# A change to a kernel

A Trainium2 kernel in raw Bass. Each change is traced through the code before it is run; then its result is given, and at the end why.

## The inputs

The reference program's inputs, by name, type and shape:

~~~text
L0_attn_x: float32 [2, 1024, 128]
L0_attn_Wq: float32 [128, 128]
L0_attn_bq: float32 [128]
L0_attn_Wk: float32 [128, 128]
L0_attn_bk: float32 [128]
L0_attn_Wv: float32 [128, 128]
L0_attn_bv: float32 [128]
L0_ffn_router_w: float32 [8, 128]
L0_ffn_w1: float32 [8, 128, 512]
L0_ffn_b1: float32 [8, 512]
L0_ffn_w2: float32 [8, 512, 128]
L0_ffn_b2: float32 [8, 128]
L0_c: float32 [2, 128]
L0_wmod: float32 [128, 768]
L1_attn_Wq: float32 [128, 1024]
L1_attn_Wk: float32 [128, 1024]
L1_attn_Wv: float32 [128, 1024]
L1_attn_Wo: float32 [1024, 128]
L1_attn_rel_emb: float32 [32, 16]
L1_ffn_wi: float32 [512, 128]
L1_ffn_bi: float32 [512]
L1_ffn_wo: float32 [128, 512]
L1_ffn_bo: float32 [128]
L1_ffn_lora_A: float32 [8, 16, 128]
L1_ffn_lora_B: float32 [8, 512, 16]
L1_ffn_gate_w: float32 [8, 128]
L1_ffn_gate_b: float32 [8]
L1_c: float32 [2, 128]
L1_wmod: float32 [128, 768]
~~~

## The kernel

This version passes the check below. Parts that the changes do not touch are left out, as marked.

~~~python
from contextlib import ExitStack
import numpy as np
import concourse.bass as bass
from concourse import mybir
F32 = mybir.dt.float32
F32R = mybir.dt.float32r
BF16 = mybir.dt.bfloat16
U32 = mybir.dt.uint32
ALU = mybir.AluOpType
ACT = mybir.ActivationFunctionType
AX = mybir.AxisListType
P = 128
B, S, D = 2, 1024, 128
TB = S // P
NT = B * TB
E = 8
F = 512
FC = F // P
N = B * S
CAP = -(-3 * N // (2 * E))
CT = CAP // P
H, DK = 16, 64
PAIRS = H // 2
R = 16
BUCKETS = 32
EPS = 1e-5
# ... lines 27 to 30 left out
CK = 512
UNITS = PAIRS * B
TILES = UNITS * TB
# ... lines 34 to 48 left out
def build(nc, rel_hot, L0_attn_x, L0_attn_Wq, L0_attn_bq, L0_attn_Wk, L0_attn_bk, L0_attn_Wv, L0_attn_bv,
# ... lines 50 to 53 left out
    with ExitStack() as ctx:
# ... lines 55 to 59 left out
        slots_in = nc.dram_tensor("slots_in", (E * CAP + N, D), F32, kind="Internal").ap()
# ... lines 61 to 63 left out
        h_high = sb("h_high", [P, N], F32R)
        h_low = sb("h_low", [P, N], F32R)
        h_parts = (h_high, h_low)
        with nc.sbuf_tensor("arena", [P, 8 * N], F32) as arena:
# ... lines 68 to 72 left out
        hT = sb("hT", [P, N])
        ident = sb("ident", [P, P])
        mod = sb("mod", [P, 2, B, 4, D])
        modc = sb("modc", [P, 2, 4, B])
        bst = sb("bst", [P, NT, 6])
        mv = sb("mv", [P, NT, 2])
# ... lines 79 to 97 left out
        st = sb("st", [P, 8, NT])
# ... lines 99 to 103 left out
        slotT = part(arena, 8192, E * CAP)
        slot_rows = part(arena, 11264, E * CAP).rearrange("p (t d) -> p t d", t=E * CT)
        wmod = [part(arena, 14336, 768), part(arena, 15104, 768)]
        siluT = part(arena, 15872, 4)
        before = part(arena, 15876, 64).bitcast(BF16)
# ... lines 109 to 131 left out
        tmp1, tmp2 = tmp[:, 0:NT, :], tmp[:, NT:2 * NT, :]
        gates = mod[:, :, :, 0:4:3, :].rearrange("p l b m d -> p (l b) m d")
# ... lines 134 to 143 left out
        zero_rows = part(arena, 11264, E * CAP)
        SC = [ps("SC0", 2 * 512), ps("SC1", 2 * 512)]
        PTW = ps("PT", 2 * 512)
        PT = [PTW[:, 0:512], PTW[:, 512:1024]]
        CX = ps("CX", 512)
        MI = ps("MI", 512)
        CX0 = [CX[:, 0:P], MI[:, 0:P]]
        four = [PT[0], PT[1], CX[:, :], MI[:, :]]
        four_sc = [SC[0][:, 0:512], SC[0][:, 512:1024], SC[1][:, 0:512], SC[1][:, 512:1024]]
        sems = {}
        def ev(name):
            if name not in sems:
                sems[name] = ctx.enter_context(nc.semaphore("s_" + name))
            return sems[name]
        C_B1, C_BQ, C_BK, C_BI, C_C, C_RW, C_GW, NROWS = 0, 32, 33, 34, 38, 42, 50, 58
        WI, LA, WO, LB = 0, 4, 5, 9
        def bc_rows(ap, n):
            return ap.unsqueeze(2).to_broadcast([ap.shape[0], ap.shape[1], n])
        def bc_tiles(ap, n):
# ... lines 163 to 168 stand in the diff
        def out_of(f):
            mine = [g for g in range(f + 1) if (fills0[g][0] == "v") == (fills0[f][0] == "v")]
            return ("v0_out" if fills0[f][0] == "v" else "qk0_out"), len(mine)
        def load_strips(sp, p):
            sp.dma_start(strips[:, p % 2, :, :],
                         bass.AP(bias_vec, p * (2 * VEC), [[1, P], [VEC, 2], [1, STRIP]])).then_inc(ev("strips%d" % (p % 2)), 16)
        def load_weights(sp, p):
# ... lines 176 to 198 stand in the diff
                    act.wait_ge(ev("pv_done"), 4 * (u - 1))
                act.copy(V1[:, u % 2, 4 * q:4 * q + 4, :].rearrange("p t d -> p (t d)"), chunk_bank(u, c)).then_inc(ev("high_out"), 1)
                return
            sign = -1.0 if kind == "q" else 1.0
            if u == 0:
                act.mul(qk[0][:, 0 if kind == "q" else 2, q * CK:(q + 1) * CK], chunk_bank(u, c), sign).then_inc(ev("high_out"), 1)
                return
            if 4 * u + c >= 6:
# ... lines 207 to 213 stand in the diff
            dve.wait_ge(ev("high_out"), 6 * u + c + 1)
            dve.scalar_tensor_tensor(out=qk[u % 2][:, k + 1, q * CK:(q + 1) * CK], in0=chunk_bank(u, c),
                                     scalar=-1.0 if kind == "q" else 1.0,
# ... lines 217 to 223 stand in the diff
            at = slice(q * CK, (q + 1) * CK)
            pool.wait_ge(ev("high_out"), 6 * u + c + 1)
            if u >= 2:
                pool.wait_ge(ev("scores"), 2 * TB * (u - 1))
            pool.tensor_copy(qk[u % 2][:, k, at], raw_qk[:, c % 2, :]).then_inc(ev("qk_high"), 1)
            pool.wait_ge(ev("qk_high"), 4 * (u - 1) + c + 1)
# ... lines 230 to 236 stand in the diff
            bank = chunk_bank(u, c)
            if u == 0:
# ... lines 239 to 245 stand in the diff
                if n >= 5:
                    pe.wait_ge(ev("woB_out"), (n - 5) // 2 + 1)
            if kind == "v":
                for t in range(4):
                    ins = pe.matmul(bank[:, t * P:(t + 1) * P], hT[:, b * S + (4 * q + t) * P:b * S + (4 * q + t + 1) * P], wpair[:, p % 2, 2, :], start=True, stop=True)
            else:
                for n, (hp, wp) in enumerate(((0, 0), (1, 0), (0, 1))):
                    rhs = h_parts[hp][:, b * S + q * CK:b * S + (q + 1) * CK]
                    if kind == "q":
                        rhs = bass.AP(h_parts[hp], b * S + S - 1 - q * CK, [[N, P], [-1, CK]])
                    ins = pe.matmul(bank, wsplit[:, p % 2, wp, "qk".index(kind), :], rhs, start=(n == 0), stop=(n == 2))
# ... lines 257 to 266 stand in the diff
                for m, (qp, kp) in enumerate(((0, 2), (0, 3), (1, 2))):
                    for hd in range(2):
                        mine = slice(hd * DK, hd * DK + DK)
# ... lines 270 to 273 left out
        def pe_turn(pe, n, hd):
            if n == 0 and hd == 0:
                pe.wait_ge(ev("high_out"), 6)
# ... lines 277 to 282 left out
            for t in range(TB):
                for r in range(2):
                    mine = slice(r * DK, r * DK + DK)
                    ins = pe.transpose(PT[r][:, t * DK:(t + 1) * DK], soft[mine, n % RING, hd, t * P:(t + 1) * P],
                                       ident[mine, mine])
                    if t == TB - 1:
                        ins.then_inc(ev("ptA_full" if hd == 0 else "ptB_full"), 1)
        def pe_values(pe, g, half):
            if half == 0:
# ... lines 292 to 297 left out
            for t in range(4 * half, 4 * half + 4):
# ... lines 299 to 303 left out
        def pe_wo(pe, g):
# ... lines 305 to 309 left out
            pe.wait_ge(ev("high_out"), chunks_until(n))
            if turns_until(n):
                pe.wait_ge(ev("wT_ready"), turns_until(n))
            for t in range(2):
                for hd in range(2):
                    mine = slice(hd * DK, hd * DK + DK)
                    dst = CX[:, (2 + t) * P:(3 + t) * P] if hd == 0 else MI[:, t * P:(t + 1) * P]
# ... lines 317 to 320 left out
        def pe_weights(pe, j):
            n = (UNITS - 1) * TB + turn_slots[j]
            if j == 0:
                pe.wait_ge(ev("ld_ffn"), 16 * 9)
                pe.wait_ge(ev("high_out"), 6 * UNITS)
# ... lines 326 to 331 left out
        def pe_slot(pe, n):
            if n + 2 < TILES:
                pe_scores(pe, n + 2)
            if 0 <= n < TILES:
                pe_turn(pe, n, 0)
            what, a, c = middle(n)
            if what == "chunk":
                pe_chunk(pe, a, c)
            elif what == "turn":
                pe_weights(pe, a)
            if 2 <= n < TILES + 2:
                pe_values(pe, (n - 2) // 2, n % 2)
            if 0 <= n < TILES:
                pe_turn(pe, n, 1)
            if n >= 4 and n % 2 == 0:
                pe_wo(pe, (n - 4) // 2)
        def turned_in(hd):
            return PTW[:, :].rearrange("p (r t q) -> p r t q", r=2, t=TB)
        def turned_out(n, hd):
            dst = PTs[:, n // 2 % 2, hd, :, (n % 2) * P:(n % 2 + 1) * P]
            return dst.rearrange("p t (r q) -> p r t q", r=2)
        def act_turned(act, n):
# ... lines 354 to 356 left out
            act.copy(turned_out(n, 0), turned_in(0)).then_inc(ev("ptA_out"), 1)
# ... lines 358 to 364 left out
        def act_slot(act, n):
# ... lines 366 to 372 left out
            elif what == "turn":
                act.wait_ge(ev("ffn_turned"), a + 1)
                w = min(4, 13 - 4 * a)
                act.copy(wT[:, 4 * a:4 * a + w, :].rearrange("p w d -> p (w d)"), MI[:, 0:w * P]).then_inc(ev("wT_ready"), 1)
            if n + 2 < TILES:
                act_exp(act, n + 2, 1)
            if n >= 3 and n % 2 == 1:
# ... lines 380 to 384 left out
                act.copy(ctxs[:, g % 4, :], CX[:, 0:2 * P]).then_inc(ev("ctx_out"), 1)
        def dve_biased(dve, n, hd):
# ... lines 387 to 389 left out
            if n % (B * TB) == 0:
                dve.wait_ge(ev("strips%d" % (u // B % 2)), 16 * (u // B // 2 + 1))
            if n >= RING:
                dve.wait_ge(ev("ptA_full" if hd == 0 else "ptB_full"), 2 * (n - RING) + 2)
            dve.tensor_tensor_reduce(soft[:, n % RING, hd, :], SC[hd][:, :], strips[:, u // B % 2, hd, i * P:i * P + S], 1.0, 3.4e38,
                                     ALU.add, ALU.min, nmax[:, j:j + 1]).then_inc(ev("nmax_done"), 1)
# ... lines 396 to 400 left out
        def dve_wo(dve, g):
# ... lines 402 to 404 left out
            for hd, bank in ((1, MI[:, 0:2 * P]), (0, CX[:, 2 * P:4 * P])):
                dve.wait_ge(ev("woA_full" if hd == 0 else "woB_full"), g + 1)
                dve.tensor_tensor(wo_out[:, g % 2, hd, :, :], bank.rearrange("p (t d) -> p t d", d=D),
                                  bc_rows(rinv[:, hd, 2 * g % 8:2 * g % 8 + 2], D),
                                  ALU.mult).then_inc(ev("woA_out" if hd == 0 else "woB_out"), 1)
        def dve_slot(dve, n):
            if n >= 5 and n % 2 == 1:
                dve_wo(dve, (n - 5) // 2)
            if n + 2 < TILES:
                dve_biased(dve, n + 2, 0)
                dve_biased(dve, n + 2, 1)
            if n >= 4 and n % 2 == 0:
                g = (n - 4) // 2
                dve.wait_ge(ev("exp_done"), 4 * g + 4)
                if g >= 4:
                    dve.wait_ge(ev("woA_out"), g - 3)
                dve.reciprocal(rinv[:, :, 2 * g % 8:2 * g % 8 + 2], rsum[:, :, 2 * g % 8:2 * g % 8 + 2]).then_inc(ev("rinv_done"), 1)
            if 0 <= n < TILES:
                dve_turned(dve, n)
        def pool_add(pool, g):
# ... lines 425 to 427 left out
            pool.tensor_tensor(x[:, t0:t0 + 2, :], x[:, t0:t0 + 2, :], wo_out[:, g % 2, 1, :, :], ALU.add).then_inc(ev("x_half"), 1)
            pool.wait_ge(ev("x_half"), g + 1)
            pool.wait_ge(ev("woA_out"), g + 1)
            pool.tensor_tensor(x[:, t0:t0 + 2, :], x[:, t0:t0 + 2, :], wo_out[:, g % 2, 0, :, :], ALU.add).then_inc(ev("x_added"), 1)
        def pool_split(pool, p):
# ... lines 433 to 435 left out
            pool.tensor_tensor(wsplit[:, p % 2, 1, :, :], wpair[:, p % 2, 0:2, :], wsplit[:, p % 2, 0, :, :].bitcast(F32),
                               ALU.subtract).then_inc(ev("w_split"), 1)
# ... lines 438 to 447 left out
        def _(sp):
# ... lines 449 to 456 left out
            for b in range(B):
                sp.dma_start(x[:, tiles(b), :], L0_attn_x[b].rearrange("(t p) d -> p t d", p=P)).then_inc(ev("ld_x%d" % b), 16)
# ... lines 459 to 469 left out
            sp.dma_start(slots_in[0:E * CAP, :].rearrange("(p r) d -> p (r d)", p=P), zero_rows).then_inc(ev("slots_zeroed"), 16)
# ... lines 471 to 474 left out
            sp.dma_start(woall[:, :, :], L1_attn_Wo.rearrange("(a p) d -> p a d", p=P)).then_inc(ev("ld_wo"), 16)
            sp.wait_ge(ev("pv0"), NT)
            sp.wait_ge(ev("scores0"), NT)
# ... lines 478 to 487 stand in the diff
                             slot_rows[:, e * CT:(e + 1) * CT, :]).then_inc(ev("slots_stored"), 16)
            for p in range(1, PAIRS):
                if p >= 2:
                    sp.wait_ge(ev("proj_full"), 12 * (p - 1))
                load_weights(sp, p)
                sp.wait_ge(ev("nmax_done"), 2 * B * TB * p)
# ... lines 494 to 511 left out
        def _(pool):
            steps = [0]
            def link(ins):
                steps[0] += 1
                ins.then_inc(ev("pool_step"), 1)
                pool.wait_ge(ev("pool_step"), steps[0])
            link(pool.memset(ident[:, :], 0.0))
# ... lines 519 to 530 left out
            pool.iota(iota_n, [[P, NT]], base=E * CAP, channel_multiplier=1,
                      allow_small_or_imprecise_dtypes=True).then_inc(ev("consts"), 1)
            pool.iota(iota_c, [[CAP, E]], base=0, channel_multiplier=0,
# ... lines 534 to 537 left out
            for b in range(B):
                pool.tensor_tensor(wog[:, b, :, :], woall[:, :, :], bc_tiles(mod[:, 1, b, 0, :], PAIRS), ALU.mult).then_inc(ev("wog_ready"), 1)
            for b in range(B):
                pool.wait_ge(ev("h_ready"), 4 + 2 * b + 2)
                link(pool.tensor_tensor(tmp2[:, tiles(b), :], h[:, tiles(b), :], bc_tiles(mod[:, 0, b, 2, :], TB), ALU.mult))
                link(pool.tensor_tensor(tmp2[:, tiles(b), :], tmp2[:, tiles(b), :], bc_tiles(mod[:, 0, b, 1, :], TB), ALU.add))
            pool.wait_ge(ev("slots_zeroed"), 16)
            pool.wait_ge(ev("slot_numbers"), 1)
            for t in range(NT):
                pool.indirect_dma_start(slots_in, bass.IndirectOffsetOnAxis(ap=slot_s[:, t:t + 1], axis=0),
                                        tmp2[:, t, :], None).then_inc(ev("scattered"), 16)
            pool_split(pool, 0)
            pool.wait_ge(ev("slots_stored"), 16 * E)
# ... lines 551 to 557 stand in the diff
            for n in range(-2, TILES + 4):
                pool_slot(pool, n)
            pool.wait_ge(ev("wT_ready"), 4)
            for w, at in enumerate((WI, LB)):
                full = wT[:, at:at + FC, :].rearrange("p c d -> p (c d)")
                link(pool.tensor_copy(w_parts[:, w, 0, :], full))
                pool.tensor_tensor(w_parts[:, w, 1, :], full, w_parts[:, w, 0, :].bitcast(F32),
                                   ALU.subtract).then_inc(ev("ffn_w_split"), 1)
            for k in range(4):
                pool.wait_ge(ev("hT_ready"), 12 + k + 1)
                at = slice(k * 512, (k + 1) * 512)
                link(pool.tensor_copy(h_ffn[0][:, at], hT[:, at]))
                pool.tensor_tensor(h_ffn[1][:, at], hT[:, at], h_ffn[0][:, at].bitcast(F32),
                                   ALU.subtract).then_inc(ev("ffn_h_split"), 1)
        @block.scalar
        def _(act):
            act.wait_ge(ev("rows_turned"), 1)
            act.copy(cols[:, 0:NROWS], MI[:, 0:NROWS]).then_inc(ev("cols_ready"), 1)
            act.wait_ge(ev("cols_ready"), 1)
            act.activation(siluT, cols[:, C_C:C_C + 4], ACT.Exp, scale=-1.0).then_inc(ev("silu_exp"), 1)
            act.wait_ge(ev("w0_turned"), 1)
# ... lines 579 to 596 stand in the diff
                        act.wait_ge(ev("hT_ready"), 4 * n + k + 1)
                        at = slice(reversed_block(k) * 512, (reversed_block(k) + 1) * 512)
                        act.copy(h_high[:, at], hT[:, at]).then_inc(ev("h_high"), 1)
            norm_roots(0)
            for k in range(4):
                act.wait_ge(ev("mod_full"), k + 1)
                act.copy(mod[:, k // 2, k % 2, :, :].rearrange("p m d -> p (m d)"), four_sc[k]).then_inc(ev("mod_copied"), 1)
            norm_out(0)
            for k in range(4):
                act.wait_ge(ev("vec_full"), k + 1)
                act.mul(vec_sb[:, k * 512:(k + 1) * 512], four[k][0:H, :], -1.0).then_inc(ev("vec_ready"), 1)
            act.wait_ge(ev("gates_ready"), 1)
            n_qk = 0
            for f, (kind, b, half) in enumerate(fills0):
                if kind == "v":
                    continue
                act.wait_ge(ev("proj0_full"), f + 1)
                dst, col = (q0T, C_BQ) if kind == "q" else (k0T, C_BK)
                act.activation(dst[:, b * S + half * 512:b * S + half * 512 + 512], four[f % 4], ACT.Identity,
                               bias=cols[:, col:col + 1]).then_inc(ev("qk0_out"), 1)
                n_qk += 1
            for i in range(NT + 2):
# ... lines 619 to 625 left out
                if i >= 2:
# ... lines 627 to 631 left out
                    act.copy(tmp[:, (j % 4) * TB:(j % 4) * TB + m, :].rearrange("p k q -> p (k q)"),
                             PT[0][:, 0:m * P]).then_inc(ev("pt0A_out"), 1)
            for b in range(B):
                norm_roots(1, (b,))
# ... lines 636 to 644 stand in the diff
                    if e >= 2:
# ... lines 646 to 660 stand in the diff
            norm_roots(3, (1,))
            norm_out(3, (1,))
            act.wait_ge(ev("logits_shifted"), 2)
            act.activation(rt[:, 1, :, :], rt[:, 0, :, :], ACT.Exp).then_inc(ev("router_exp"), 1)
            for k in range(4):
# ... lines 666 to 668 left out
                act.copy(lowrank[0], MI[:, :]).then_inc(ev("low_ready"), 1)
                for j in range(2):
                    for c in range(FC):
# ... lines 672 to 675 left out
                        act.activation(act_r[:, j, c, :], four_sc[n % 4], ACT.Relu,
                                       bias=cols[:, C_BI + c:C_BI + c + 1]).then_inc(ev("relu_out"), 1)
        @block.vector
        def _(dve):
            steps = [0]
            def link(ins):
                steps[0] += 1
                ins.then_inc(ev("dve_step"), 1)
                dve.wait_ge(ev("dve_step"), steps[0])
            tt, ts, red = dve.tensor_tensor, dve.tensor_scalar, dve.tensor_reduce
            dve.wait_ge(ev("silu_exp"), 1)
            link(ts(siluT, siluT, 1.0, None, ALU.add))
            link(dve.reciprocal(siluT, siluT))
            tt(siluT, siluT, cols[:, C_C:C_C + 4], ALU.mult).then_inc(ev("silu_ready"), 1)
            def norm_variance(n, b):
                for t in range(b * TB, b * TB + TB):
                    ins = dve.bn_aggr(mv[:, t, :], bst[:, t, :])
                link(ins)
                ts(st[:, 2, tiles(b)], mv[:, tiles(b), 1], EPS, None, ALU.add).then_inc(ev("var_ready"), 1)
            def norm_stats(n, batches=(0, 1)):
                for b in batches:
                    if n == 0:
                        dve.wait_ge(ev("ld_x%d" % b), 16)
                    if n == 3:
                        dve.wait_ge(ev("x_added"), GROUPS - 4 + 4 * b)
                    for t in range(b * TB, b * TB + TB):
# ... lines 702 to 721 stand in the diff
            view = MI[:, 64:64 + 16].rearrange("p (l m b) -> p l m b", l=2, m=4)
            dve.tensor_copy(modc[:, :, 0:4:2, :], view[:, :, 0:4:2, :]).then_inc(ev("modc_ready"), 1)
            ts(modc[:, :, 1:4:2, :], view[:, :, 1:4:2, :], 1.0, None, ALU.add).then_inc(ev("modc_ready"), 1)
            dve.wait_ge(ev("mod_copied"), 4)
            ts(g_pos, gates, 0.0, None, ALU.is_ge)
            ts(g_up, gates, 0.25, None, ALU.max)
            link(ts(g_down, gates, -0.25, None, ALU.min))
            link(tt(g_up, g_up, g_down, ALU.subtract))
            link(tt(g_up, g_up, g_pos, ALU.mult))
            link(tt(gates, g_up, g_down, ALU.add))
            ts(mod[:, 0, :, 2, :], mod[:, 0, :, 2, :], 1.0, None, ALU.add).then_inc(ev("gates_ready"), 1)
            dve.wait_ge(ev("gates_ready"), 1)
            dve.wait_ge(ev("ld_bv"), 16)
            for f, (kind, b, half) in enumerate(fills0):
                if kind != "v":
                    continue
                dve.wait_ge(ev("proj0_full"), f + 1)
                t0 = b * TB + 4 * half
                tt(v0[:, t0:t0 + 4, :], four[f % 4].rearrange("p (t d) -> p t d", d=D), bc_tiles(bvb, 4),
                   ALU.add).then_inc(ev("v0_out"), 1)
            dve.wait_ge(ev("consts"), 8)
            for i in range(NT + 4):
                if i < NT:
                    w = (i % TB + 1) * P
                    dve.wait_ge(ev("scores0"), i + 1)
                    link(tt(SC[i % 2][:, w - P:w], SC[i % 2][:, w - P:w], causal, ALU.add))
                    link(red(st[:, 6, i:i + 1], SC[i % 2][:, 0:w], AX.X, ALU.max))
                    ts(nmax[:, i % 4:i % 4 + 1], st[:, 6, i:i + 1], -QK_SCALE, None, ALU.mult).then_inc(ev("nmax0"), 1)
# ... lines 750 to 773 left out
            def router_probs(n):
                lg = MI[:, 0:NT * E].rearrange("p (t e) -> p t e", e=E)
                dve.wait_ge(ev("logits_full"), n + 1)
                if n == 1:
                    dve.wait_ge(ev("ld_ffn"), 16 * 9)
                    link(tt(rt[:, 0, :, :], lg, bc_tiles(gbb, NT), ALU.add))
                else:
                    link(dve.tensor_copy(rt[:, 0, :, :], lg))
                link(red(st[:, 7, :], rt[:, 0, :, :], AX.X, ALU.max))
                tt(rt[:, 0, :, :], rt[:, 0, :, :], bc_rows(st[:, 7, :], E), ALU.subtract).then_inc(ev("logits_shifted"), 1)
                dve.wait_ge(ev("router_exp"), n + 1)
                link(red(st[:, 6, :], rt[:, 1, :, :], AX.X, ALU.add))
                link(dve.reciprocal(st[:, 6, :], st[:, 6, :]))
                link(tt(rt[:, 0, :, :], rt[:, 1, :, :], bc_rows(st[:, 6, :], E), ALU.mult))
            def first_max(best, hot):
                link(red(best, rt[:, 0, :, :], AX.X, ALU.max))
                link(tt(rt[:, 1, :, :], rt[:, 0, :, :], bc_rows(best, E), ALU.is_equal))
                link(tt(rt[:, 1, :, :], rt[:, 1, :, :], bc_tiles(iota8, NT), ALU.mult))
                link(red(st[:, 6, :], rt[:, 1, :, :], AX.X, ALU.min))
                link(tt(hot, bc_tiles(iota8, NT), bc_rows(st[:, 6, :], E), ALU.is_equal))
            router_probs(0)
            first_max(st[:, 7, :], rt[:, 2, :, :])
            dve.tensor_copy(hot1b[:, 1:, :], rt[:, 2, :, :]).then_inc(ev("hot_ready"), 1)
            link(tt(rt[:, 3, :, :], rt[:, 2, :, :], bc_tiles(iota_c, NT), ALU.mult))
            link(red(st[:, 5, :], rt[:, 3, :, :], AX.X, ALU.add))
            dve.wait_ge(ev("ranks_full"), 1)
            link(tt(rt[:, 3, :, :], rt[:, 2, :, :], MI[:, P:2 * P].rearrange("p (t e) -> p t e", e=E), ALU.mult))
            link(red(st[:, 4, :], rt[:, 3, :, :], AX.X, ALU.add))
            link(ts(st[:, 3, :], st[:, 4, :], float(CAP), None, ALU.is_lt))
            link(tt(st[:, 7, :], st[:, 7, :], st[:, 3, :], ALU.mult))
            link(tt(st[:, 6, :], st[:, 4, :], st[:, 5, :], ALU.add))
            link(tt(st[:, 6, :], st[:, 6, :], iota_n, ALU.subtract))
            link(tt(st[:, 6, :], st[:, 6, :], st[:, 3, :], ALU.mult))
# ... lines 807 to 843 stand in the diff
                    norm_rows(3, (0,))
            norm_stats(3, (1,))
            norm_rows(3, (1,))
            router_probs(1)
            first_max(st[:, 7, :], rt[:, 2, :, :])
            link(dve.scalar_tensor_tensor(out=rt[:, 0, :, :], in0=rt[:, 2, :, :], scalar=-2.0, in1=rt[:, 0, :, :],
                                          op0=ALU.mult, op1=ALU.add))
            first_max(st[:, 5, :], rt[:, 3, :, :])
            link(tt(rt[:, 3, :, :], rt[:, 3, :, :], rt[:, 2, :, :], ALU.subtract))
            ts(st[:, 4, :], st[:, 5, :], 1.0, None, ALU.mult).then_inc(ev("hot2_ready"), 1)
            dve.wait_ge(ev("hot2_ready"), 1)
            link(tt(st[:, 7, :], st[:, 7, :], st[:, 5, :], ALU.add))
            def write_out(k):
                dve.wait_ge(ev("y_full"), k + 1)
                y = h[:, 4 * k:4 * k + 4, :]
                dve.scalar_tensor_tensor(out=y, in0=bc_tiles(bob, 4), scalar=2.0,
                                         in1=CX[:, :].rearrange("p (t d) -> p t d", d=D), op0=ALU.mult, op1=ALU.add).then_inc(ev("y_out"), 1)
                dve.wait_ge(ev("y_out"), k + 1)
                for t in range(4):
                    ins = dve.scalar_tensor_tensor(out=y[:, t, :], in0=y[:, t, :], scalar=st[:, 7, 4 * k + t:4 * k + t + 1],
                                                   in1=mod[:, 1, k // 2, 3, :], op0=ALU.mult, op1=ALU.mult)
                link(ins)
                tt(x[:, 4 * k:4 * k + 4, :], x[:, 4 * k:4 * k + 4, :], y, ALU.add).then_inc(ev("y_ready"), 1)
# ... lines 867 to 871 left out
            for k in range(4):
                dve.wait_ge(ev("low_ready"), k + 1)
                tt(lowrank[1], MI[:, :], lowrank[0].bitcast(F32), ALU.subtract).then_inc(ev("low_split"), 1)
                dve.wait_ge(ev("low_split"), k + 1)
                for j in range(2):
# ... lines 877 to 880 left out
                    tt(masked[:, j, 1, :], PT[j][:, :], lowrank[1].bitcast(F32), ALU.mult).then_inc(ev("masked"), 1)
# ... lines 882 to 885 left out
                for c in range(FC):
                    dve.wait_ge(ev("relu_out"), 8 * k + FC + c + 1)
                    tt(act_r[:, 0, c, :], act_r[:, 0, c, :], act_r[:, 1, c, :], ALU.add).then_inc(ev("hidden_sum"), 1)
            write_out(3)
        @block.tensor
        def _(pe):
            mm = pe.matmul
            def keep_clock(bank, n):
                for _ in range(n):
                    mm(bank[:, 0:P], ident[:, :], ident[:, :], start=True, stop=True)
            pe.wait_ge(ev("consts"), 8)
            pe.wait_ge(ev("ld_rows"), 16 * 8)
            pe.transpose(MI[:, 0:NROWS], rows[0:NROWS, :], ident[0:NROWS, 0:NROWS]).then_inc(ev("rows_turned"), 1)
            keep_clock(four[0], 12)
            pe.wait_ge(ev("ld_w0"), 48)
            for n in range(3):
                ins = pe.transpose(SC[0][:, n * P:(n + 1) * P], w0raw[:, n, :], ident[:, :])
            ins.then_inc(ev("w0_turned"), 1)
            pe.wait_ge(ev("w0T_ready"), 1)
            keep_clock(four[0], 5)
# ... lines 906 to 908 left out
            for k in range(4):
                mm(four_sc[k], siluT[:, k:k + 1].to_broadcast([P, P]), wmod[k // 2][:, 2 * D:6 * D],
                   start=True, stop=True).then_inc(ev("mod_full"), 1)
            for layer in range(2):
                for n, m in enumerate((0, 1, 3, 4)):
                    at = 64 + layer * 8 + n * 2
# ... lines 915 to 928 stand in the diff
            pe.wait_ge(ev("ld_rel"), 32)
            pe.wait_ge(ev("modc_ready"), 2)
            for k in range(4):
                mm(four[k][0:H, :], rel_sb, hot_sb[:, k * 512:(k + 1) * 512], start=True, stop=True).then_inc(ev("vec_full"), 1)
            pe.wait_ge(ev("vec_ready"), 4)
            for f, (kind, b, half) in enumerate(fills0):
# ... lines 935 to 937 left out
                pe.wait_ge(ev("hT_ready"), 2 * b + half + 1)
                at = b * S + half * 512
                if kind == "v":
                    for t in range(4):
                        ins = mm(four[f % 4][:, t * P:(t + 1) * P], hT[:, at + t * P:at + (t + 1) * P], w0T[:, 2, :],
                                 start=True, stop=True)
                else:
                    ins = mm(four[f % 4], w0T[:, "qk".index(kind), :], hT[:, at:at + 512], start=True, stop=True)
# ... lines 946 to 948 left out
            for i in range(NT + 3):
# ... lines 950 to 977 left out
                if i >= 3:
                    j = i - 3
                    pe.wait_ge(ev("pt0A_out"), j + 1)
                    nB = sum(1 for a in range(j + 1) if a % TB >= 4)
# ... lines 982 to 990 left out
            keep_clock(four_sc[3], 14)
            def logits(n, col, batches=(0, 1)):
                keep_clock(four[0], 4)
                pe.wait_ge(ev("hT_ready"), 4 * (2 * n + 1) + 2 * batches[-1] + 2)
                for t in range(batches[0] * TB, batches[-1] * TB + TB):
                    ins = mm(MI[:, t * E:(t + 1) * E], hT[:, t * P:(t + 1) * P], cols[:, col:col + E], start=True, stop=True)
                if batches[-1] == 1:
                    ins.then_inc(ev("logits_full"), 1)
            for b in range(B):
                norm(1, (b,))
                logits(0, C_RW, (b,))
            pe.wait_ge(ev("hot_ready"), 1)
            for t in range(NT):
                mm(MI[:, P + t * E:2 * P], ones, hot1b[:, t:t + 1, :].to_broadcast([P, NT - t, E]),
                   start=(t == 0), stop=False, skip_group_check=True)
            ins = mm(MI[:, P:2 * P], before, hot1b[:, 1:, :].rearrange("p t e -> p (t e)"), start=False, stop=True,
                     skip_group_check=True)
# ... lines 1008 to 1034 stand in the diff
                    if d >= 2:
                        pe.wait_ge(ev("expert_out"), d - 1)
                    for t in range(CT):
                        for c in range(FC):
                            ins = mm(PT[d % 2][:, t * P:(t + 1) * P], gelu[:, d % 2, c, t * P:(t + 1) * P], w2[:, d, c, :],
# ... lines 1040 to 1055 stand in the diff
                pe.wait_ge(ev("x_added"), GROUPS)
                logits(1, C_GW, (b,))
            def base(k):
                pe.wait_ge(ev("ffn_h_split"), k + 1)
                for c in range(FC):
                    if k >= 1:
                        pe.wait_ge(ev("relu_out"), 8 * k - 3 + c)
                    for n, (wp, hp) in enumerate(passes):
                        mm(four_sc[c], w_parts[:, 0, wp, c * P:(c + 1) * P], h_ffn[hp][:, k * 512:(k + 1) * 512],
# ... lines 1065 to 1068 left out
            def choices(k):
                if k >= 1:
                    pe.wait_ge(ev("low_split"), k)
                mm(MI[:, :], wT[:, LA, :], hT[:, k * 512:(k + 1) * 512], start=True, stop=True).then_inc(ev("low_full"), 1)
                for j in range(2):
                    if k == 0 and j == 0:
                        keep_clock(CX, 10)
# ... lines 1076 to 1078 left out
                    for t in range(4):
                        ins = pe.transpose(PT[j][:, t * P:(t + 1) * P], hot_wide[:, j, t, :], ident[:, :])
# ... lines 1081 to 1124 left out
~~~

## The check

Each version is built for the chip and then run in the instruction-level simulator with its race detector on. The run must end, and the outputs must be finite and agree with the reference within bounds. A version can fail by a data race, a semaphore race, a deadlock, NaN or inf, wrong values, a read of memory that it has not written, or a refusal by the build. The simulator fills memory that was never written with NaN and refuses most reads of bytes that still belong to an earlier tile.

## Change 1, to the kernel above

~~~diff
--- before.py
+++ after.py
@@ -163,6 +163,10 @@
             return ap.unsqueeze(1).to_broadcast([ap.shape[0], n, ap.shape[1]])
         def reversed_block(k):
             return 2 * (k // 2) + 1 - k % 2
+        def quarter(k):
+            return slice(4 * k, 4 * k + 4)
+        def batches_until(n, b):
+            return 2 * n + b + (1 if (n, b) < (2, 0) else 0)
         def tiles(b):
             return slice(b * TB, (b + 1) * TB)
         fills0 = [(kind, b, half) for b in range(B) for kind in "qkv" for half in range(2)]
@@ -176,23 +180,31 @@
             for n, w in enumerate((L1_attn_Wq, L1_attn_Wk, L1_attn_Wv)):
                 sp.dma_start(wpair[:, p % 2, n, :], w[:, bass.ts(p, P)]).then_inc(ev("ld_pair"), 16)
         chunks = [("q", 0), ("k", 0), ("q", 1), ("k", 1), ("v", 0), ("v", 1)]
+        first_chunks = [("q", 0), ("k", 1), ("v", 1), ("k", 0), ("q", 1), ("v", 0)]
         chunk_slots = (0, 1, 2, 3, 5, 7)
+        second_slots = (1, 2, 3, 4, 5, 7)
+        def slots_of(u):
+            return second_slots if u == 1 else chunk_slots
+        def chunk_of(u, c):
+            return (first_chunks if u == 0 else chunks)[c]
         turn_slots = (0, 1, 3, 5)
         def middle(n):
             u, i = n // TB, n % TB
-            if 0 <= u < UNITS - 1 and i in chunk_slots:
-                return "chunk", u + 1, chunk_slots.index(i)
+            if 0 <= u < UNITS - 1 and i in slots_of(u + 1):
+                return "chunk", u + 1, slots_of(u + 1).index(i)
             if u == UNITS - 1 and i in turn_slots:
                 return "turn", turn_slots.index(i), 0
             return "none", 0, 0
         def chunks_until(n):
-            return 6 * min(n // TB + 1, UNITS) + (sum(1 for i in chunk_slots if i <= n % TB) if n // TB < UNITS - 1 else 0)
+            return 6 * min(n // TB + 1, UNITS) + (sum(1 for i in slots_of(n // TB + 1) if i <= n % TB) if n // TB < UNITS - 1 else 0)
         def turns_until(n):
             return sum(1 for i in turn_slots if (UNITS - 1) * TB + i <= n)
+        def rows_bank(n, k):
+            return (CX, MI)[k - 2][:, :] if n == 2 and k >= 2 else four_sc[k]
         def chunk_bank(u, c):
             return four[c % 4] if u == 0 else MI[:, :]
         def act_chunk(act, u, c):
-            kind, q = chunks[c]
+            kind, q = chunk_of(u, c)
             act.wait_ge(ev("proj_full"), 6 * u + c + 1)
             if kind == "v":
                 if u >= 2:
@@ -207,7 +219,7 @@
                 act.wait_ge(ev("low_out"), 4 * u + c - 1)
             act.mul(raw_qk[:, c % 2, :], chunk_bank(u, c), sign).then_inc(ev("high_out"), 1)
         def dve_chunk(dve, u, c):
-            kind, q = chunks[c]
+            kind, q = chunk_of(u, c)
             if kind == "v":
                 return
             k = 0 if kind == "q" else 2
@@ -217,7 +229,7 @@
                                      in1=qk[u % 2][:, k, q * CK:(q + 1) * CK].bitcast(F32),
                                      op0=ALU.mult, op1=ALU.subtract).then_inc(ev("low_out"), 1)
         def pool_chunk(pool, u, c):
-            kind, q = chunks[c]
+            kind, q = chunk_of(u, c)
             if kind == "v":
                 return
             k = 0 if kind == "q" else 2
@@ -230,7 +242,7 @@
             pool.tensor_tensor(qk[u % 2][:, k + 1, at], raw_qk[:, c % 2, :], qk[u % 2][:, k, at].bitcast(F32),
                                ALU.subtract).then_inc(ev("low_out"), 1)
         def pe_chunk(pe, u, c):
-            kind, q = chunks[c]
+            kind, q = chunk_of(u, c)
             b, p = u % B, u // B
             if c == 0 and b == 0:
                 pe.wait_ge(ev("w_split"), p + 1)
@@ -239,7 +251,7 @@
                 if c >= 4:
                     pe.wait_ge(ev("low_out"), c - 3)
             else:
-                n = (u - 1) * TB + chunk_slots[c]
+                n = (u - 1) * TB + slots_of(u)[c]
                 if u == 1 and c == 0:
                     pe.wait_ge(ev("low_out"), 4)
                 pe.wait_ge(ev("high_out"), 6 * u + c)
@@ -257,10 +269,12 @@
             ins.then_inc(ev("proj_full"), 1)
         def pe_scores(pe, n):
             u, i = n // TB, n % TB
-            if i == 0:
+            if n == 0:
+                pe.wait_ge(ev("low_out"), 3)
+            elif n == TB // 2 or i == 0:
                 pe.wait_ge(ev("low_out"), 4 * u + 4)
             if n == 0:
-                pe.wait_ge(ev("hT_ready"), 12)
+                pe.wait_ge(ev("hT_ready"), 10)
             else:
                 pe.wait_ge(ev("nmax_done"), 2 * n)
             for k in range(2):
@@ -478,10 +492,9 @@
             load_strips(sp, 0)
             load_strips(sp, 1)
             sp.wait_ge(ev("scattered"), 16 * NT)
-            for half in range(2):
-                at = half * E * CT // 2
-                sp.dma_start(slot_rows[:, at:at + E * CT // 2, :],
-                             slots_in[at * P:(at + E * CT // 2) * P, :].rearrange("(t p) d -> p t d", p=P)).then_inc(ev("slots_loaded%d" % half), 16)
+            for e in range(E):
+                sp.dma_start(slot_rows[:, e * CT:(e + 1) * CT, :],
+                             slots_in[e * CAP:(e + 1) * CAP, :].rearrange("(t p) d -> p t d", p=P)).then_inc(ev("slots_loaded%d" % e), 16)
             for e in range(E):
                 sp.wait_ge(ev("expert_out"), e + 1)
                 sp.dma_start(slots_out[e * CAP:(e + 1) * CAP, :].rearrange("(t p) d -> p t d", p=P),
@@ -551,7 +564,7 @@
             for t in range(NT):
                 pool.indirect_dma_start(tmp1[:, t, :], None, slots_out,
                                         bass.IndirectOffsetOnAxis(ap=slot_g[:, t:t + 1], axis=0)).then_inc(ev("gathered%d" % (t // 4)), 16)
-            for k in range(4):
+            for k in range(2, 4):
                 pool.wait_ge(ev("h_high"), k + 1)
                 at = slice(reversed_block(k) * 512, (reversed_block(k) + 1) * 512)
                 pool.tensor_tensor(h_low[:, at], hT[:, at], h_high[:, at].bitcast(F32), ALU.subtract).then_inc(ev("h_split"), 1)
@@ -579,18 +592,18 @@
             act.copy(w0T.rearrange("p w d -> p (w d)"), SC[0][:, 0:384]).then_inc(ev("w0T_ready"), 1)
             def norm_roots(n, batches=(0, 1)):
                 for b in batches:
-                    act.wait_ge(ev("var_ready"), 2 * n + b + 1)
+                    act.wait_ge(ev("var_ready"), batches_until(n, b))
                     act.activation(st[:, 3, tiles(b)], st[:, 2, tiles(b)], ACT.Sqrt).then_inc(ev("root_ready"), 1)
-            def norm_out(n, batches=(0, 1)):
+            def norm_out(n, batches=(0, 1), halves=(0, 1)):
                 layer, m = n // 2, 2 * (n % 2)
                 if n == 0:
                     act.wait_ge(ev("modc_ready"), 2)
-                for k in [2 * b + half for b in batches for half in range(2)]:
+                for k in [2 * b + half for b in batches for half in halves]:
                     act.wait_ge(ev("h_turned"), 4 * n + k + 1)
                     dst = hT[:, k * 512:(k + 1) * 512]
                     if n == 2:
                         dst = bass.AP(hT, reversed_block(k) * 512 + 511, [[N, P], [-1, 512]])
-                    act.activation(dst, four_sc[k], ACT.Identity,
+                    act.activation(dst, rows_bank(n, k), ACT.Identity,
                                    scale=modc[:, layer, m + 1, k // 2:k // 2 + 1],
                                    bias=modc[:, layer, m, k // 2:k // 2 + 1]).then_inc(ev("hT_ready"), 1)
                     if n == 2:
@@ -636,9 +649,6 @@
                 norm_out(1, (b,))
             act.wait_ge(ev("logits_shifted"), 1)
             act.activation(rt[:, 1, :, :], rt[:, 0, :, :], ACT.Exp).then_inc(ev("router_exp"), 1)
-            for k in range(0, 6, 2):
-                act.wait_ge(ev("slots_turned"), k + 1)
-                act.copy(slotT[:, k * 512:(k + 1) * 512], four[k % 4]).then_inc(ev("slotT_act"), 1)
             for e in range(E):
                 for c in range(FC):
                     act.wait_ge(ev("hidden_full"), e * FC + c + 1)
@@ -646,15 +656,21 @@
                         act.wait_ge(ev("expert_full"), e - 1)
                     act.activation(gelu[:, e % 2, c, 0:CAP], four_sc[c][:, 0:CAP], ACT.Gelu,
                                    bias=cols[:, e * FC + c:e * FC + c + 1]).then_inc(ev("gelu_out"), 1)
-            norm_roots(2, (0,))
-            norm_out(2, (0,))
-            for c in range(6):
+            for k in range(2):
+                act.wait_ge(ev("var_quarter"), k + 1)
+                act.activation(st[:, 3, quarter(k)], st[:, 2, quarter(k)], ACT.Sqrt).then_inc(ev("root_quarter"), 1)
+                if k == 0:
+                    norm_out(2, (0,), (0,))
+            for c in range(3):
                 act_chunk(act, 0, c)
-                if c == 0:
-                    norm_roots(2, (1,))
-            norm_out(2, (1,))
+            norm_out(2, (0,), (1,))
+            for c in range(3, 6):
+                act_chunk(act, 0, c)
+            norm_roots(2, (1,))
             for n in range(-2, TILES + 2):
                 act_slot(act, n)
+                if n == 0:
+                    norm_out(2, (1,))
                 if n == TILES - 1:
                     norm_roots(3, (0,))
             norm_out(3, (0,))
@@ -702,20 +718,22 @@
                         ins = dve.bn_stats(bst[:, t, :], x[:, t, :])
                     link(ins)
                     norm_variance(n, b)
+            def norm_scaled(some):
+                root, var = st[:, 3, some], st[:, 2, some]
+                link(dve.reciprocal(st[:, 4, some], root))
+                link(tt(st[:, 4, some], st[:, 4, some], var, ALU.mult))
+                link(tt(st[:, 4, some], st[:, 4, some], root, ALU.add))
+                link(ts(st[:, 4, some], st[:, 4, some], 0.5, None, ALU.mult))
+                link(dve.reciprocal(st[:, 5, some], st[:, 4, some]))
+                for t in range(some.start, some.stop):
+                    ins = ts(h[:, t, :], x[:, t, :], mv[:, t, 0:1], st[:, 5, t:t + 1], ALU.subtract, ALU.mult)
+                    if t % 4 == 3:
+                        ins.then_inc(ev("h_ready"), 1)
             def norm_rows(n, batches=(0, 1)):
                 for b in batches:
-                    dve.wait_ge(ev("var_ready"), 2 * n + b + 1)
-                    dve.wait_ge(ev("root_ready"), 2 * n + b + 1)
-                    root, var = st[:, 3, tiles(b)], st[:, 2, tiles(b)]
-                    link(dve.reciprocal(st[:, 4, tiles(b)], root))
-                    link(tt(st[:, 4, tiles(b)], st[:, 4, tiles(b)], var, ALU.mult))
-                    link(tt(st[:, 4, tiles(b)], st[:, 4, tiles(b)], root, ALU.add))
-                    link(ts(st[:, 4, tiles(b)], st[:, 4, tiles(b)], 0.5, None, ALU.mult))
-                    link(dve.reciprocal(st[:, 5, tiles(b)], st[:, 4, tiles(b)]))
-                    for t in range(b * TB, b * TB + TB):
-                        ins = ts(h[:, t, :], x[:, t, :], mv[:, t, 0:1], st[:, 5, t:t + 1], ALU.subtract, ALU.mult)
-                        if t % 4 == 3:
-                            ins.then_inc(ev("h_ready"), 1)
+                    dve.wait_ge(ev("var_ready"), batches_until(n, b))
+                    dve.wait_ge(ev("root_ready"), batches_until(n, b))
+                    norm_scaled(tiles(b))
             norm_stats(0)
             norm_rows(0)
             dve.wait_ge(ev("modc_full"), 1)
@@ -807,37 +825,59 @@
             link(tt(slot_s, st[:, 6, :], iota_n, ALU.add))
             link(ts(st[:, 4, :], st[:, 4, :], float(CAP - 1), None, ALU.min))
             tt(slot_g, st[:, 4, :], st[:, 5, :], ALU.add).then_inc(ev("slot_numbers"), 1)
-            for k in range(1, 6, 2):
-                dve.wait_ge(ev("slots_turned"), k + 1)
-                dve.tensor_copy(slotT[:, k * 512:(k + 1) * 512], four[k % 4]).then_inc(ev("slotT_dve"), 1)
             dve.wait_ge(ev("ld_b2"), 16)
+            def slots_out_of_bank(e):
+                dve.wait_ge(ev("slots_turned"), e + 1)
+                dve.tensor_copy(slotT[:, e * CAP:(e + 1) * CAP], (CX, MI)[e % 2][:, 0:CAP]).then_inc(ev("slotT_ready"), 1)
+            for e in range(2):
+                slots_out_of_bank(e)
             for e in range(E):
+                if e + 2 < E:
+                    slots_out_of_bank(e + 2)
                 dve.wait_ge(ev("expert_full"), e + 1)
                 tt(slot_rows[:, e * CT:(e + 1) * CT, :], PT[e % 2][:, 0:CAP].rearrange("p (t d) -> p t d", d=D),
                    bc_tiles(b2b[:, e, :], CT), ALU.add).then_inc(ev("expert_out"), 1)
-            for b in range(B):
-                for q in (2 * b, 2 * b + 1):
-                    quarter = slice(4 * q, 4 * q + 4)
-                    dve.wait_ge(ev("gathered%d" % q), 16 * 4)
-                    for t in range(4 * q, 4 * q + 4):
-                        ins = dve.scalar_tensor_tensor(out=tmp1[:, t, :], in0=tmp1[:, t, :], scalar=st[:, 7, t:t + 1],
-                                                       in1=mod[:, 0, b, 3, :], op0=ALU.mult, op1=ALU.mult)
-                    link(ins)
-                    ins = tt(x[:, quarter, :], x[:, quarter, :], tmp1[:, quarter, :], ALU.add)
-                    ins.then_inc(ev("x_quarter"), 1)
-                    dve.wait_ge(ev("x_quarter"), q + 1)
-                    for t in range(4 * q, 4 * q + 4):
-                        ins = dve.bn_stats(bst[:, t, :], x[:, t, :])
+            def gathered(q):
+                dve.wait_ge(ev("gathered%d" % q), 16 * 4)
+                for t in range(4 * q, 4 * q + 4):
+                    ins = dve.scalar_tensor_tensor(out=tmp1[:, t, :], in0=tmp1[:, t, :], scalar=st[:, 7, t:t + 1],
+                                                   in1=mod[:, 0, q // 2, 3, :], op0=ALU.mult, op1=ALU.mult)
                 link(ins)
-                norm_variance(2, b)
-                if b == 0:
-                    norm_rows(2, (0,))
-            for c in range(3):
+                link(tt(x[:, quarter(q), :], x[:, quarter(q), :], tmp1[:, quarter(q), :], ALU.add))
+                for t in range(4 * q, 4 * q + 4):
+                    ins = dve.bn_stats(bst[:, t, :], x[:, t, :])
+                link(ins)
+            def quarter_variance(q):
+                for t in range(4 * q, 4 * q + 4):
+                    ins = dve.bn_aggr(mv[:, t, :], bst[:, t, :])
+                link(ins)
+                ts(st[:, 2, quarter(q)], mv[:, quarter(q), 1], EPS, None, ALU.add).then_inc(ev("var_quarter"), 1)
+                dve.wait_ge(ev("var_quarter"), q + 1)
+            def quarter_rows(q):
+                dve.wait_ge(ev("root_quarter"), q + 1)
+                norm_scaled(quarter(q))
+            def split_h(k):
+                at = slice(reversed_block(k) * 512, (reversed_block(k) + 1) * 512)
+                dve.wait_ge(ev("h_high"), k + 1)
+                tt(h_low[:, at], hT[:, at], h_high[:, at].bitcast(F32), ALU.subtract).then_inc(ev("h_split"), 1)
+            gathered(0)
+            quarter_variance(0)
+            quarter_rows(0)
+            gathered(1)
+            quarter_variance(1)
+            split_h(0)
+            quarter_rows(1)
+            for c in range(2):
                 dve_chunk(dve, 0, c)
+            gathered(2)
+            split_h(1)
+            for c in range(3, 5):
+                dve_chunk(dve, 0, c)
+            gathered(3)
+            norm_variance(2, 1)
+            dve_slot(dve, -2)
             norm_rows(2, (1,))
-            for c in range(3, 6):
-                dve_chunk(dve, 0, c)
-            for n in range(-2, TILES + 4):
+            for n in range(-1, TILES + 4):
                 dve_slot(dve, n)
                 if n == TILES - 1:
                     norm_stats(3, (0,))
@@ -915,14 +955,16 @@
                     ins = mm(MI[:, at:at + 2], wmod[layer][:, m * D:(m + 1) * D], siluT[:, 2 * layer:2 * layer + 2],
                              start=True, stop=True)
             ins.then_inc(ev("modc_full"), 1)
+            def turn_rows(n, k):
+                pe.wait_ge(ev("h_ready"), 4 * n + k + 1)
+                for t in range(4):
+                    ins = pe.transpose(rows_bank(n, k)[:, t * P:(t + 1) * P], h[:, 4 * k + t, :], ident[:, :])
+                ins.then_inc(ev("h_turned"), 1)
             def norm(n, batches=(0, 1)):
                 for k in [2 * b + half for b in batches for half in range(2)]:
-                    if k > 0 and n != 2:
+                    if k > 0:
                         keep_clock(four_sc[k], 7 if k == 2 else 2)
-                    pe.wait_ge(ev("h_ready"), 4 * n + k + 1)
-                    for t in range(4):
-                        ins = pe.transpose(four_sc[k][:, t * P:(t + 1) * P], h[:, 4 * k + t, :], ident[:, :])
-                    ins.then_inc(ev("h_turned"), 1)
+                    turn_rows(n, k)
             keep_clock(four[0], 12)
             pe.wait_ge(ev("mod_copied"), 4)
             norm(0)
@@ -1008,27 +1050,28 @@
             ins.then_inc(ev("ranks_full"), 1)
             pe.wait_ge(ev("scattered"), 16 * NT)
             keep_clock(four_sc[3], 8)
-            pe.wait_ge(ev("slots_loaded0"), 16)
             pe.wait_ge(ev("slot_numbers"), 1)
-            for k in range(6):
-                if k == 3:
-                    pe.wait_ge(ev("slots_loaded1"), 16)
-                if k >= 4:
-                    pe.wait_ge(ev("slotT_act" if k % 2 == 0 else "slotT_dve"), (k - 4) // 2 + 1)
-                for t in range(4):
-                    ins = pe.transpose(four[k % 4][:, t * P:(t + 1) * P], slot_rows[:, 4 * k + t, :], ident[:, :])
+            def turn_slots(e):
+                pe.wait_ge(ev("slots_loaded%d" % e), 16)
+                if e >= 2:
+                    pe.wait_ge(ev("slotT_ready"), e - 1)
+                for t in range(CT):
+                    ins = pe.transpose((CX, MI)[e % 2][:, t * P:(t + 1) * P], slot_rows[:, e * CT + t, :], ident[:, :])
                 ins.then_inc(ev("slots_turned"), 1)
-            pe.wait_ge(ev("slotT_act"), 3)
-            pe.wait_ge(ev("slotT_dve"), 3)
+            turn_slots(0)
+            turn_slots(1)
             pe.wait_ge(ev("ld_w1"), 16)
             pe.wait_ge(ev("ld_w2"), 16)
             for e in range(E + 1):
                 if e < E:
+                    pe.wait_ge(ev("slotT_ready"), e + 1)
                     for c in range(FC):
                         if e >= 1:
                             pe.wait_ge(ev("gelu_out"), (e - 1) * FC + c + 1)
                         mm(four_sc[c][:, 0:CAP], w1[:, e, c * P:(c + 1) * P], slotT[:, e * CAP:(e + 1) * CAP],
                            start=True, stop=True).then_inc(ev("hidden_full"), 1)
+                    if e + 2 < E:
+                        turn_slots(e + 2)
                 if e >= 1:
                     d = e - 1
                     pe.wait_ge(ev("gelu_out"), d * FC + FC)
@@ -1040,16 +1083,31 @@
                                      start=(c == 0), stop=(c == FC - 1))
                     ins.then_inc(ev("expert_full"), 1)
             pe.wait_ge(ev("gelu_out"), E * FC)
-            pe.wait_ge(ev("gathered1"), 16 * 4)
-            keep_clock(four_sc[3], 24)
-            norm(2, (0,))
+            keep_clock(four_sc[3], 16)
+            pe.wait_ge(ev("gathered0"), 16 * 4)
+            keep_clock(four_sc[3], 16)
+            turn_rows(2, 0)
+            keep_clock(four_sc[3], 12)
+            pe.wait_ge(ev("h_split"), 1)
+            for c in range(3):
+                pe_chunk(pe, 0, c)
+            keep_clock(four_sc[3], 8)
+            turn_rows(2, 1)
+            keep_clock(four_sc[3], 8)
             pe.wait_ge(ev("h_split"), 2)
-            for c in range(6):
-                pe_chunk(pe, 0, c)
-            norm(2, (1,))
+            pe_chunk(pe, 0, 3)
+            pe_chunk(pe, 0, 4)
+            pe_slot(pe, -2)
+            pe_chunk(pe, 0, 5)
+            pe.wait_ge(ev("wog_ready"), 2)
+            pe_slot(pe, -1)
+            pe_slot(pe, 0)
+            pe.wait_ge(ev("high_out"), 5)
+            pe.wait_ge(ev("low_out"), 4)
+            turn_rows(2, 2)
+            turn_rows(2, 3)
             pe.wait_ge(ev("h_split"), 4)
-            pe.wait_ge(ev("wog_ready"), 2)
-            for n in range(-2, TILES + 3):
+            for n in range(1, TILES + 3):
                 pe_slot(pe, n)
             for b in range(B):
                 norm(3, (b,))
~~~

### Trace

**Step 1. The diff in order.**
- New helpers `quarter` and `batches_until`.
- `first_chunks` reorders unit 0. `second_slots` (1,2,3,4,5,7) moves unit 1's chunks. `rows_bank` sends norm 2, k=2,3 to CX and MI.
- act/dve/pool/pe chunk functions take `chunk_of`.
- `pe_scores(0)` waits `low_out` 3 and `hT_ready` 10. Tile 4 waits `low_out` 4.
- SP: eight slot loads on `slots_loaded0..7`.
- Pool: `h_split` only for k=2,3.
- Act: slotT copies removed, quarter roots, late `norm_out(2,(1,))`.
- DVE: slotT copies through CX/MI, per-quarter norm, `split_h` 0,1, `dve_slot(-2)` before `norm_rows(2,(1,))`.
- PE: `turn_rows`, per-expert `turn_slots`, new interleaving.

**Step 2. Do unit 0's first chunks read only finished data?**
Norm 2 writes k=0 into block `reversed_block(0)` = 1 (columns 512..1023), reversed. Chunk 0 (q0) reads from `S - 1 - 0` downward, columns 1023..512. Chunks 1 (k1) and 2 (v1) read 512..1023. All need block 1, which `h_split` 1 covers. Chunks 3, 4, 5 (k0, q1, v0) read block 0, and PE waits `h_split` 2 first. The order matches.

**Step 3. Banks of unit 0.**
`four[c % 4]`: PT0, PT1, CX, MI, PT0, PT1. Chunk 4 reuses PT0 after `low_out` 1. That increment is DVE's chunk 0, which itself waited `high_out` 1. Chunk 5 reuses PT1 after `low_out` 2 (chunk 1). DVE skips c=2 and c=5, both v, so its order 0,1,3,4 gives `low_out` 1..4. Both readers of each bank are covered.

**Step 4. `pe_scores(0)` on `low_out` 3.**
Tiles 0..3 use q columns 0..511 and all of k. Three increments mean q0, k1, k0, with high parts behind `high_out` 4. Tile 4 needs q1, and `n == TB // 2` waits 4. The `SC[0]` banks were last read by `norm_out` k=0,1, at `hT_ready` 4+4+2 = 10, and the `SC[1]` banks before that, by act's Gelu. The lowered constants are exact.

**Step 5. Is PT0 free for `pe_turn(0,0)` although PE waited only 3?**
DVE reads PT0 for chunk 4. `pe_scores(1)` waits `nmax_done` 2, issued by DVE after chunk 4 and after `gathered(3)`. VectorE is a strict FIFO according to the Trainium skill's PSUM page; several `link` waits also lie between. `pe_turn` waits `high_out` 6, so act's reads of PT0 and PT1 are done.

**Step 6. Counters.**
`var_ready`: norms 0 and 1 give 4, norm 2 only batch 1, so 5. `batches_until(2,1)` = 4+1+0 = 5, (3,0) = 6, (3,1) = 7; (1,1) = 2+1+1 = 4. `root_ready` follows it. `var_quarter` and `root_quarter` reach 2. `h_ready`: 8, then 9 and 10 from quarters, 11 and 12 from `norm_rows(2,(1,))`; `turn_rows(2,k)` waits 9..12. `h_turned` is 4 per norm, so norm 3 starts at 13. `h_split`: DVE 1,2, Pool 3,4. Pool waits `h_high` 3, which act gives after slot 0, itself behind chunk 3, which needed `h_split` 2. Two engines increment, but in a forced order. The same holds for `low_out`: Pool's fifth needs chunk (1,0), behind PE's `low_out` 4.

**Step 7. Is there a cycle across the four engines?**
DVE: rows 0, gathered 1, variance 1, `split_h(0)` (act `h_high` 1, given at k=0), rows 1 (`root_quarter` 2, given before act chunk 0). PE: turn 0, `h_split` 1, chunks 0..2, turn 1 (`h_ready` 10), `h_split` 2. DVE chunks 0,1 need act chunks 0,1, served by PE chunks 0..2. Act's `norm_out` k=1 needs turn 1; then `split_h(1)`. PE chunks 3 and 4 follow, then scores 0 (DVE chunk 3), then chunk 5. DVE's `dve_slot(-2)` needs scores 0. `norm_rows(2,(1,))` needs `root_ready` 5, after act chunk 5, which PE issues after scores 0 with no further DVE need. Scores 1 need `nmax_done` 2, already given. It closes without a cycle.

**Step 8. Slots -2..0 before batch 1 is normalised.**
Do they need Pool, which is parked on `h_high` 3? `second_slots` begins at 1, so `middle(0)` is "none" and no chunk runs. PE's slot 0 does scores 2 and the turns, no values. `wog_ready` is issued earlier on Pool. After slot 0 PE writes CX (last chunk 2, `high_out` 3) and MI (chunk 3, `high_out` 4 and `low_out` 3) behind waits 5 and 4. Act reads both after its slot 0, and PE waits `h_split` 4 before slot 1, so chunk (1,0) cannot overwrite MI early.

**Step 9. Chunk at slot 4.**
`pe_wo(0)` also runs in slot 4 and writes MI. `chunks_until(4)` = 6+4 = 10, and chunk (1,3) gives `high_out` 10. Slot 5: chunk 4 has n=5 and waits `woB_out` 1, which DVE gives at the start of its slot 5. Slot 7 waits 2. Act's chunk (1,3) waits `low_out` 6, Pool's (1,1), issued two slots before. Scores 8 in slot 6 wait `low_out` 8, with k1 produced in slot 4.

**Step 10. Expert pipeline.**
PE turns 0 and 1 into CX and MI after `slot_numbers`, which follows the rank reads of MI. e=0: `slotT_ready` 1, hidden, `turn_slots(2)` on CX after 1. e=4: `slotT_ready` 5, then turn 6 waits 5. e=7: 8 and no turn. DVE copies e+2 before expert e; PE has turned e+2 before it produces `expert_full` e+1. `slot_rows[e]` is overwritten only after `slots_turned` e+1. Each slot load has its own semaphore, waited at the full 16. PE waits `slotT_ready` 8, so MI and CX are free for chunks 2 and 3.

**Step 11. Names and removed waits.**
The local `turn_slots(e)` in the tensor block shadows the tuple only there; `middle` and `pe_weights` keep the outer one. The printed waiters on `slotT_act`, `slotT_dve` and `x_quarter` are gone; the `link` on the add replaces the last.

**Step 12. Aliasing.**
`dve_slot(-2)` now writes `soft` before `norm_rows(2,(1,))` writes `h`, and DVE writes low q/k before `gathered(2)` reads `tmp1`. The layouts of `soft`, `qk` and `tmp` are left out. Act's high q/k writes could already overlap batch 1's gathers in the passing code, which makes a shared `tmp1`/`qk` range unlikely. `gathered(3)` precedes the `soft` write.

**Step 13. Weighing.**
No printed line shows a fault. The riskiest new access is norm 2's use of CX and MI amid the attention slots, closed by `pe.wait_ge(ev("h_split"), 4)` and the `high_out`/`low_out` waits before it. The remaining risk lies in unseen aliasing. The forecast is a pass.

Verdict before the run: it passes the check (chance of passing: 82 in 100).

### Result

The version passed the check. It also gave the right result on a Trainium2 chip.

## Why change 1 passed

A near version deadlocked:

~~~text
DeadlockException: Deadlock detected!
simulate(): machine quiescent with 53 timeline(s) still parked — deadlock:
  core 0 I-115: parked on SemWait { wait: SyncWait { sync_type: semaphore, id: 132, ant_name: Some("s_nmax_done"), wait_mode: sem_ge_imm, wait_value: Some(32), wait_reg: None }, receive_overhead_ns: 0 }
  core 0 I-1251: parked on SemWait { wait: SyncWait { sync_type: semaphore, id: 168, ant_name: Some("s_var_ready"), wait_mode: sem_ge_imm, wait_value: Some(6), wait_reg: None }, receive_overhead_ns: 8 }
[cut]
~~~

From that version to this one:

~~~diff
--- before.py
+++ after.py
@@ -166,4 +166,6 @@
         def quarter(k):
             return slice(4 * k, 4 * k + 4)
+        def batches_until(n, b):
+            return 2 * n + b + (1 if (n, b) < (2, 0) else 0)
         def tiles(b):
             return slice(b * TB, (b + 1) * TB)
@@ -591,5 +593,5 @@
             def norm_roots(n, batches=(0, 1)):
                 for b in batches:
-                    act.wait_ge(ev("var_ready"), 2 * n + b + 1)
+                    act.wait_ge(ev("var_ready"), batches_until(n, b))
                     act.activation(st[:, 3, tiles(b)], st[:, 2, tiles(b)], ACT.Sqrt).then_inc(ev("root_ready"), 1)
             def norm_out(n, batches=(0, 1), halves=(0, 1)):
@@ -730,6 +732,6 @@
             def norm_rows(n, batches=(0, 1)):
                 for b in batches:
-                    dve.wait_ge(ev("var_ready"), 2 * n + b + 1)
-                    dve.wait_ge(ev("root_ready"), 2 * n + b + 1)
+                    dve.wait_ge(ev("var_ready"), batches_until(n, b))
+                    dve.wait_ge(ev("root_ready"), batches_until(n, b))
                     norm_scaled(tiles(b))
             norm_stats(0)
~~~

The change is most easily broken at the `var_ready` count. Norms 0 and 1 raise it twice each, giving 4. Norm 2's batch 0 now signals `var_quarter` instead, so only `norm_variance(2, 1)` raises `var_ready`, to 5.

`batches_until(2, 1)` is 4 + 1 + 0 = 5, so both `norm_roots(2, (1,))` on act and `norm_rows(2, (1,))` on DVE can pass. `root_ready` also reaches 5 there. Norm 3 then waits for 6 and 7.

The near version kept `2 * n + b + 1`, which is 6 for (2, 1). The sixth increment comes only from norm 3's statistics, which DVE reaches only after slot `TILES - 1` of its slot loop. DVE itself waits for 6 before slot -1, and act waits for 6 before its slot loop. Nobody can supply it.

The message shows I-1251 parked on `s_var_ready` at 6, likely one of these two. I-115 on `s_nmax_done` at 32 is likely SP's `2 * B * TB * p` with p = 1, a follow-on: DVE had passed only `dve_slot(dve, -2)`, worth 2.

The rule comes from the code and is confirmed by the message: a wait on a running total must count only the increments made before it. In the kernel before the change, norm 2 still raised `var_ready` twice, so the old formula was exact.

The trace in hindsight. Step 6 decided it: "norm 2 only batch 1, so 5", then 5, 6 and 7 from `batches_until`, matches the increments. Step 7 uses `root_ready` 5 and finds no cycle. Step 13 named norm 2's use of CX and MI as the riskiest access, whereas the near run broke at the counter; that access is closed too, by the waits in step 8.

Step 12 rested on left-out layouts of `soft`, `qk` and `tmp` and called sharing unlikely, which is a guess. The pass with the race detector on, and the right result on the chip, speak against a harmful overlap but do not show the layout. Step 9 leans on the left-out start of `pe_wo` for its `n`.

To carry over. When part of a stage is moved to a new semaphore, recount every later wait on the old one, on every engine that uses the formula, and check that the last increment it needs comes before the wait.
